# Attention step re-interleaved across Sync, Vector and Scalar (layer-norm statistics, turned-half add, weight evacuations); router scores in the FFN computed with a joined hi/lo weight tile

A Trainium2 kernel in raw Bass, reviewed for correctness before it was run.

## The reference

~~~python
import numpy as np
import jax
import jax.numpy as jnp
def _softmax(x, axis=-1):
    return jax.nn.softmax(x, axis=axis)
def _gelu(x):
    return jax.nn.gelu(x, approximate=True)
def _silu(x):
    return jax.nn.silu(x)
def _sigmoid(x):
    return jax.nn.sigmoid(x)
def _layernorm(x, axis=-1, eps=1e-05):
    m = jnp.mean(x, axis=axis, keepdims=True)
    v = jnp.var(x, axis=axis, keepdims=True)
    return (x - m) / jnp.sqrt(v + eps)
def _scatter_add(tgt, idx, src, axis=0):
    return tgt.at[idx].add(src)
def _segment_sum(src, seg, n):
    return jax.ops.segment_sum(src, seg, n)
kernel_name = 'mk_xattn_ffn_d1_seqx_r2_4f4bd9'
def setup_inputs(seed: int=0):
    np.random.seed(seed)
    _w = jnp.asarray
    def _rec_inputs():
        import jax
        import jax.numpy as jnp
        _rk = jax.random.key(seed)
        x = -0.000125 + 0.9999 * jax.random.normal(jax.random.fold_in(_rk, 1), (8, 512, 2048), jnp.float32)
        _lenS = 512 - jax.random.randint(jax.random.fold_in(_rk, 7), (8,), 0, max(1, 512 // 4) + 1, jnp.int32)
        _lenS2 = 512 - jax.random.randint(jax.random.fold_in(_rk, 8), (8,), 0, max(1, 512 // 4) + 1, jnp.int32)
        _ctx_4096P = jax.random.normal(jax.random.fold_in(_rk, 11), (8, 16, 2048), jnp.float32)
        _ctx_4096c = jax.random.dirichlet(jax.random.fold_in(_rk, 511), 0.3 * jnp.ones((16,), jnp.float32), (8, 512))
        _ctx_4096t = jnp.einsum('bsk,bkd->bsd', _ctx_4096c, _ctx_4096P)
        _ctx_4096t = _ctx_4096t * jax.lax.rsqrt(jnp.mean(jnp.square(_ctx_4096t)) + 1e-12) * 0.953939
        ctx_4096 = -1.52775e-05 + 0.999936 * (_ctx_4096t + 0.3 * jax.random.normal(jax.random.fold_in(_rk, 611), (8, 512, 2048), jnp.float32))
        return (x, ctx_4096)
    x, ctx_4096 = _rec_inputs()
    def _L0_xattn_setup():
        import jax, jax.numpy as jnp
        import numpy as np
        H = 8
        C = 2
        def _autocorrelation(Q, K, V):
            B, L, D = Q.shape
            d = D // H
            q = Q.reshape(B, L, H, d).transpose(0, 2, 1, 3)
            k = K.reshape(B, L, H, d).transpose(0, 2, 1, 3)
            v = V.reshape(B, L, H, d).transpose(0, 2, 1, 3)
            qf = jnp.fft.fft(q, axis=2)
            kf = jnp.fft.fft(k, axis=2)
            corr = jnp.fft.ifft(qf * jnp.conj(kf), axis=2).real
            topk = int(C * np.log(L))
            w, idx = jax.lax.top_k(corr.transpose(0, 1, 3, 2), topk)
            w = jax.nn.softmax(w, axis=-1)
            pos = jnp.arange(L)[:, None]
            out = jnp.zeros_like(v)
            for i in range(topk):
                g = jnp.minimum(idx[:, :, None, :, i] + pos, L - 1)
                out = out + w[:, :, None, :, i] * jnp.take_along_axis(v, g, axis=2)
            return out.transpose(0, 2, 1, 3).reshape(B, L, D)
        key = jax.random.key(seed)
        k1, k2, k3 = jax.random.split(key, 3)
        B, L, D = (16, 256, 2048)
        Q = jax.random.normal(k1, (B, L, D), dtype=jnp.float32)
        K = jax.random.normal(k2, (B, L, D), dtype=jnp.float32)
        V = jax.random.normal(k3, (B, L, D), dtype=jnp.float32)
        return {'Q': Q, 'K': K, 'V': V}
    _L0_xattn_all = _L0_xattn_setup()
    _L0_xattn_in = {k: v for k, v in _L0_xattn_all.items() if k in ()}
    del _L0_xattn_all
    def _L0_ffn_setup():
        import jax, jax.numpy as jnp
        import numpy as np
        IN_F = 2048
        OUT_F = 2048
        RANK = 8
        NUM_EXPERTS = 64
        TOP_K = 16
        ROUTER_DIM = 16
        ALPHA = 32
        SCALING = ALPHA / TOP_K
        BOTTLENECK = NUM_EXPERTS * RANK
        key = jax.random.key(seed)
        ks = jax.random.split(key, 5)
        x = jax.random.normal(ks[0], (4, 2048, IN_F), dtype=jnp.float32)
        bound_a = float(np.sqrt(6.0 / IN_F))
        A_w = jax.random.uniform(ks[1], (BOTTLENECK, IN_F), jnp.float32, -bound_a, bound_a)
        B_w = jax.random.normal(ks[2], (OUT_F, BOTTLENECK), dtype=jnp.float32) * 0.02
        Wq_w = jax.random.normal(ks[3], (ROUTER_DIM, IN_F), dtype=jnp.float32) * 0.02
        keys = jax.random.normal(ks[4], (NUM_EXPERTS, ROUTER_DIM), dtype=jnp.float32) * 0.01
        return {'x': x, 'A_w': A_w, 'B_w': B_w, 'Wq_w': Wq_w, 'keys': keys}
    _L0_ffn_all = _L0_ffn_setup()
    _L0_ffn_in = {k: v for k, v in _L0_ffn_all.items() if k in ('A_w', 'B_w', 'Wq_w', 'keys')}
    del _L0_ffn_all
    return {'x': x, 'ctx_4096': ctx_4096, 'L0_ffn_A_w': _L0_ffn_in['A_w'], 'L0_ffn_B_w': _L0_ffn_in['B_w'], 'L0_ffn_Wq_w': _L0_ffn_in['Wq_w'], 'L0_ffn_keys': _L0_ffn_in['keys']}
def reference(x, ctx_4096, L0_ffn_A_w, L0_ffn_B_w, L0_ffn_Wq_w, L0_ffn_keys):
    import jax
    import jax.numpy as jnp
    def _L0_xattn_ref(Q, K, V):
        import jax, jax.numpy as jnp
        import numpy as np
        H = 8
        C = 2
        def _autocorrelation(Q, K, V):
            B, L, D = Q.shape
            d = D // H
            q = Q.reshape(B, L, H, d).transpose(0, 2, 1, 3)
            k = K.reshape(B, L, H, d).transpose(0, 2, 1, 3)
            v = V.reshape(B, L, H, d).transpose(0, 2, 1, 3)
            qf = jnp.fft.fft(q, axis=2)
            kf = jnp.fft.fft(k, axis=2)
            corr = jnp.fft.ifft(qf * jnp.conj(kf), axis=2).real
            topk = int(C * np.log(L))
            w, idx = jax.lax.top_k(corr.transpose(0, 1, 3, 2), topk)
            w = jax.nn.softmax(w, axis=-1)
            pos = jnp.arange(L)[:, None]
            out = jnp.zeros_like(v)
            for i in range(topk):
                g = jnp.minimum(idx[:, :, None, :, i] + pos, L - 1)
                out = out + w[:, :, None, :, i] * jnp.take_along_axis(v, g, axis=2)
            return out.transpose(0, 2, 1, 3).reshape(B, L, D)
        return _autocorrelation(Q, K, V)
    def _L0_ffn_ref(x, A_w, B_w, Wq_w, keys):
        import jax, jax.numpy as jnp
        import numpy as np
        IN_F = 2048
        OUT_F = 2048
        RANK = 8
        NUM_EXPERTS = 64
        TOP_K = 16
        ROUTER_DIM = 16
        ALPHA = 32
        SCALING = ALPHA / TOP_K
        BOTTLENECK = NUM_EXPERTS * RANK
        q = jnp.einsum('bsd,rd->bsr', x, Wq_w)
        scores = jnp.einsum('bsr,er->bse', q, keys)
        top_vals, top_idx = jax.lax.top_k(scores, TOP_K)
        top_w = jax.nn.softmax(top_vals, axis=-1)
        gate = jnp.sum(jax.nn.one_hot(top_idx, NUM_EXPERTS, dtype=top_w.dtype) * top_w[..., None], axis=-2)
        z = jnp.einsum('bsd,nd->bsn', x, A_w)
        z = z.reshape(*z.shape[:-1], NUM_EXPERTS, RANK)
        z_gated = (z * gate[..., None]).reshape(*z.shape[:-2], BOTTLENECK)
        out = jnp.einsum('bsn,on->bso', z_gated, B_w) * SCALING
        return out
    x = x + _L0_xattn_ref(_layernorm(x, axis=-1), ctx_4096, ctx_4096)
    x = x + _L0_ffn_ref(_layernorm(x, axis=-1), L0_ffn_A_w, L0_ffn_B_w, L0_ffn_Wq_w, L0_ffn_keys)
    return x
_drawn_inputs = setup_inputs
def setup_inputs(seed=0):
    import zlib
    import numpy as np
    out = dict(_drawn_inputs(seed))
    spreads = {}
    factors = {}
    for name, (base, spread) in spreads.items():
        noise = np.random.default_rng([zlib.crc32(name.encode()), seed]).standard_normal(out[name].shape)
        drawn = base * np.exp(spread * noise) if base else spread * noise
        out[name] = jnp.asarray(drawn.astype(out[name].dtype))
    for name, factor in factors.items():
        out[name] = (out[name] * factor).astype(out[name].dtype)
    return out
~~~

## The kernel before

This version passed the check below.

Parts that the change does not touch are left out, as marked.

~~~python
from contextlib import ExitStack
import numpy as np
import concourse.bass as bass
from concourse import mybir
F32 = mybir.dt.float32
F32R = mybir.dt.float32r
ALU = mybir.AluOpType
ACT = mybir.ActivationFunctionType
B, L, D = 8, 512, 2048
P = 128
CH = 512
GPB = D // CH
GROUPS = B * GPB
LT = L // P
CT = CH // P
TOPK = 12
NEG = -3.0e38
EPS = 1e-5
NFFN, EXPERTS, RANK, RDIM, TOPE = 512, 64, 8, 16, 16
SCALING = 2.0
TOKENS = B * L
TT = TOKENS // P
KD = D // P
KN = NFFN // P
def transform_tables():
    H = L // 2
# ... lines 27 to 105 left out
def attention_phase(nc, sems, x, ctx, tables, x2, rstd2, shift2):
    with ExitStack() as st:
        def sb(name, shape, dt=F32):
            return st.enter_context(nc.sbuf_tensor(name, shape, dt))
        def ps(name, shape):
            return st.enter_context(nc.psum_tensor(name, shape, F32))
        def sem(name):
            return sems.enter_context(nc.semaphore(name))
# ... lines 114 to 204 left out
        W_BLOCKS = (2, 3, 0, 1)
# ... lines 206 to 221 left out
        def _(sp):
            def whole(buf):
                return buf[:, 0].rearrange("p j c -> p (j c)") if buf is v_cyc else buf[:].rearrange("p j c -> p (j c)")
            for j, buf in enumerate((pick, e, v_cyc, xr)):
                sp.dma_start(whole(buf), x[0, j * P:(j + 1) * P, :]).then_inc(start_loaded, 16)
            def load_xq(k, r, off):
                sp.dma_start(xq[:], at_group(x_t, k, r, off)).then_inc(xq_loaded, 16)
            def load_v(k, r, off, last_used):
# ... lines 230 to 233 left out
                last = ctx[bass.ds(k + later, 1), L - 1:L, q * CH:(q + 1) * CH].rearrange("o p c -> (o p) c")
                sp.dma_start(v_last[:], last.broadcast_to((P, CH))).then_inc(v_loaded, 16)
            load_v(-1, 2, 0, None)
            load_xq(-1, 2, 0)
# ... lines 238 to 241 left out
            sp.dma_start(v_cyc[:, 1].rearrange("p n c -> p (n c)"), tables["wts"]).then_inc(tables_loaded, 16)
            sp.wait_ge(stat_used, 1)
            sp.dma_start(pick[:].rearrange("p n c -> p (n c)"), tables["back"]).then_inc(tables_loaded, 16)
            def body(k, r, a, b, c, f):
                i = 4 * k + 2 + r
                def stat_pair(m):
                    if has_stats(k, r):
                        for h in range(2):
                            n = stat_at(k, r, 2 * m + h)
                            if not (m < 1 and r == 0):
                                sp.wait_ge(stat_used, n)
                            tile, q = (8 * r + 2 * m + h) // GPB, (2 * m + h) % GPB
                            sp.dma_start(stat_in[:, h, :], x[bass.ds(k + 1, 1), tile * P:(tile + 1) * P, q * CH:(q + 1) * CH]
                                         .rearrange("o p c -> (o p) c")).then_inc(stat_loaded[h], 16)
                if has_stats(k, r) and r == 0:
                    sp.wait_ge(x_norm_ready, 2 * (k + 1))
                stat_pair(0)
                if f:
                    sp.wait_ge(pair_ready, pair_q(i, 1) + 1)
                    load_xq(k, r, 1)
                stat_pair(1)
                stat_pair(2)
                if f:
                    sp.wait_ge(v_twisted, 2 * i + 2)
                    load_v(k, r, 1, i + 1)
                stat_pair(3)
                if c:
                    sp.wait_ge(x2_stat, LT * (i - 1))
                    sp.dma_start(x2_t[:, bass.ds(LT * k, LT), r * CH:(r + 1) * CH], xr[:]).then_inc(stored, 16)
                if b:
                    if c:
                        sp.wait_ge(stored, 16 * (i - 1))
                    else:
                        sp.wait_ge(x_norm_ready, 2)
                    sp.dma_start(xr[:], at_group(x_t, k, r, -1)).then_inc(xr_loaded, 16)
            steps(sp, body)
            sp.wait_ge(stored, 16 * GROUPS)
        @block.tensor
        def _(pe):
            def fwd_mm(out, n, rhs, start, stop):
                return nc.tensor.matmul(out[:], fwd[:, n, :], rhs, start=start, stop=stop)
            def split_mm(out, lhs_hi, lhs_lo, rhs_hi, rhs_lo, start, stop):
                nc.tensor.matmul(out, lhs_hi, rhs_hi, start=start, stop=False)
                nc.tensor.matmul(out, lhs_hi, rhs_lo, start=False, stop=False)
                return nc.tensor.matmul(out, lhs_lo, rhs_hi, start=False, stop=stop)
            pe.wait_ge(tables_loaded, 16 * 6)
            def body(k, r, a, b, c, f):
                i = 4 * k + 2 + r
                if a:
                    pe.wait_ge(v_folded, i + 1)
                    for n in range(4):
# ... lines 293 to 295 left out
                        for h in range(2):
                            last = fwd_mm(bank, 2 * n + h, v_fold[:, 2 * (n // 2) + h, :], h == 0, h == 1)
                        last.then_inc(evac_ready, 1)
                for n in range(2):
                    if a:
# ... lines 301 to 307 left out
                        for h in range(2):
                            last = fwd_mm(bank[1], 4 * n + 2 + h, src[:, h, :], h == 0, h == 1)
                        last.then_inc(pair_ready, 1)
                    if b:
                        pe.wait_ge(w_folded, 3 * CT * i)
# ... lines 313 to 378 left out
                def out(h):
# ... lines 380 to 382 left out
                    for part, rows in enumerate(((0, 2, 5, 7), (1, 3, 4, 6))):
                        for n, row in enumerate(rows):
                            t = 8 * h + 4 * part + n
                            last = split_mm(pair_ps[h][part][:], back_hi[:, t, :], back_lo[:, t, :],
                                            r_hi[:, row, :], r_lo[:, row, :], n == 0, n == 3)
                    last.then_inc(pair_ready, 1)
                for h in range(2):
                    if a:
# ... lines 391 to 395 left out
        def _(dve):
            held = [0]
            def hold(sem_, value):
                dve.wait_ge(sem_, value)
                nc.vector.memset(pace[:, held[0] % 32:held[0] % 32 + 1], 0.0)
                held[0] += 1
            def norm_begin(bn, tmp, step, n):
                mv, ve = tmp[0], tmp[1]
                for j in range(LT):
                    nc.vector.bn_aggr(mv[:, j, :], bn[:, j, :, :].rearrange("p g s -> p (g s)")).then_inc(step, 1)
                dve.wait_ge(step, 9 * n + 4)
                nc.vector.tensor_scalar(ve[:, :, 0], mv[:, :, 1], EPS, None, ALU.add).then_inc(step, 1)
            def norm_end(tmp, step, sqrt_done, n, scale, shift_, ready):
                mv, ve, sd, t = tmp
                y0, t = sd[:, :, 1], t[:, :, 0]
# ... lines 411 to 417 left out
                dve.wait_ge(step, 9 * n + 8)
                nc.vector.tensor_scalar(t, t, -0.5, 1.5, ALU.mult, ALU.add).then_inc(step, 1)
                dve.wait_ge(step, 9 * n + 9)
                nc.vector.tensor_tensor(scale[:, cols], t, y0, ALU.mult).then_inc(ready, 1)
                dve.wait_ge(ready, 2 * n + 1)
                nc.vector.scalar_tensor_tensor(shift_[:, cols], mv[:, :, 0], -1.0, scale[:, cols],
                                               ALU.mult, ALU.mult).then_inc(ready, 1)
            def low_half(n, buf, slot, row):
                dve.wait_ge(hi_done, n + 1)
                nc.vector.tensor_tensor(buf[:, row, :], prod[:, slot, 0, :],
                                        (p_hi if buf is p_lo else r_hi)[:, row, :].bitcast(F32), ALU.subtract).then_inc(lo_done, 1)
            def products(blocks, half, slot_of, pair, spec_of, buf, spec_wait, weights, between):
                count = 2 * len(blocks)
                for n in range(count):
                    blk = blocks[n // 2]
                    c_ps, s_ps = pair_ps[(n // 2) % 2]
                    c_v, s_v = spec_of(blk)
                    if n % 2 == 0:
                        dve.wait_ge(pair_ready, pair(n // 2) + 1)
                        spec_wait(blk)
                    slot = slot_of(n)
                    if not (isinstance(half(n), int) and half(n) < 3):
                        dve.wait_ge(lo_done, half(n) - 2)
                    first_v, second_v = (c_v, s_v) if n % 2 == 0 else (s_v, c_v)
                    if not weights and n % 2 == 1:
# ... lines 443 to 445 left out
                        if weights and blk < 2:
                            nc.vector.scalar_tensor_tensor(prod[:, slot, 0, :], c_ps[:], 1.0, first_v, ALU.add, ALU.mult)
                        else:
                            nc.vector.tensor_tensor(prod[:, slot, 0, :], c_ps[:], first_v, ALU.mult)
                        op = nc.vector.tensor_tensor(prod[:, slot, 1, :], s_ps[:], second_v, ALU.mult)
                    op.then_inc(prod_ready, 1)
                    if n >= 2:
                        low_half(half(n - 2), buf, slot_of(n - 2), 2 * blocks[n // 2 - 1] + n % 2)
                    between(n)
                for n in range(count - 2, count):
                    low_half(half(n), buf, slot_of(n), 2 * blocks[n // 2] + n % 2)
            dve.wait_ge(start_loaded, 16 * LT)
            for j, buf in enumerate((pick, e, v_cyc, xr)):
                for q in range(GPB):
                    op = nc.vector.bn_stats(bn_x[:, j, q, :], buf[:, 0, q, :] if buf is v_cyc else buf[:, q, :])
            op.then_inc(stat_used, 1)
            dve.wait_ge(stat_used, 1)
            norm_begin(bn_x, norm_x, x_norm_step, 0)
            norm_end(norm_x, x_norm_step, x_sqrt_done, 0, rstd, shift, x_norm_ready)
            dve.wait_ge(tables_loaded, 16 * 6)
            dve.wait_ge(tables_split, 3)
            nc.vector.tensor_tensor(lags_lo[:], v_neg[:, 0:2, :], lags_hi[:].bitcast(F32), ALU.subtract).then_inc(tables_split, 1)
            for lo, hi, src in ((wts_lo, wts_hi, v_cyc[:, 1]), (back_lo, back_hi, pick)):
                nc.vector.tensor_tensor(lo[:].rearrange("p n m -> p (n m)"), src[:].rearrange("p n c -> p (n c)"),
                                        hi[:].rearrange("p n m -> p (n m)").bitcast(F32), ALU.subtract).then_inc(tables_split, 1)
            def body(k, r, a, b, c, f):
                i = 4 * k + 2 + r
                cyc, cyc_before = r % 2, (r + 1) % 2
                def stat_pair(m):
                    if has_stats(k, r):
                        for h in range(2):
                            tile, q = (8 * r + 2 * m + h) // GPB, (2 * m + h) % GPB
                            dve.wait_ge(stat_loaded[h], 16 * (8 * k + 4 * r + m + 1))
                            nc.vector.bn_stats(bn_x[:, tile, q, :], stat_in[:, h, :]).then_inc(stat_used, 1)
                def weights_low(tiles):
                    for l in tiles:
                        if b:
                            dve.wait_ge(evac_done, evac_wt(i, l) + 1)
                            nc.vector.tensor_tensor(w_lo[l], evac_ps[l % 2][:], w_hi[:, l, :].bitcast(F32),
                                                    ALU.subtract).then_inc(w_lo_done, 1)
                weights_low((0, 1))
                if not a:
                    weights_low((2, 3))
                if a:
                    products((0, 1), lambda n: half_p(i, n), lambda n: slot_p(i, n), lambda n: pair_q(i, n),
                             lambda blk: (v_cyc[:, cyc, 2 * blk, :], v_cyc[:, cyc, 2 * blk + 1, :]), p_lo,
                             lambda blk: dve.wait_ge(evac_done, evac_cyc(i, 2 * blk + 1) + 1), False,
                             lambda n: weights_low((2, 3)) if n == 2 else None)
                    dve.wait_ge(prod_ready, half_p(i, 3) + 1)
                    nc.vector.scalar_tensor_tensor(v_cyc[0:1, cyc, 0, :], v_last[0:1, :], float(L), v_cyc[0:1, cyc, 0, :],
                                                   ALU.mult, ALU.add).then_inc(dc_done, 1)
                    if not b:
                        nc.vector.memset(pace[:, 32:33], 0.0).then_inc(pair_done, 2)
                stat_pair(0)
                if c:
                    for h in range(2):
                        dve.wait_ge(lag_ready, lag_flip(i, h) + 1)
                        nc.vector.tensor_tensor(xr[:, 3 - h, :], lag_ps[h][:], xr[:, 3 - h, :], ALU.add).then_inc(flip_used, 1)
                def x2_statistics():
                    dve.wait_ge(pair_done, 2 * i)
                    for j in range(LT):
                        if j == 2:
                            dve.wait_ge(flip_used, 2 * (i - 1))
                        nc.vector.bn_stats(bn_x2[:, j, r, :], xr[:, j, :]).then_inc(x2_stat, 1)
                    if r == 3:
                        hold(x2_stat, LT * (i - 1))
                        norm_begin(bn_x2, norm_x2, x2_norm_step, k)
                stat_pair(1)
                if b:
                    dve.wait_ge(dc_done, i)
                    def spec_wait(blk):
                        if blk >= 2:
                            dve.wait_ge(evac_done, evac_neg(i - 1, 2 * (blk - 2) + 1) + 1)
                    def between(n):
                        if n == 1:
                            stat_pair(2)
                        if n == 5:
                            stat_pair(3)
                            if has_stats(k, r) and r == 1:
                                hold(stat_used, 16 * k + 17)
                                norm_begin(bn_x, norm_x, x_norm_step, k + 1)
                    products(W_BLOCKS, lambda n: half_r(i, n), lambda n: slot_r(i, n), lambda n: pair_w(i, n),
                             lambda blk: ((v_cyc[:, cyc_before, 2 * blk, :], v_cyc[:, cyc_before, 2 * blk + 1, :]) if blk < 2
                                          else (v_neg[:, 2 * blk - 4, :], v_neg[:, 2 * blk - 3, :])), r_lo,
                             spec_wait, True, between)
                if c:
                    x2_statistics()
                if b:
                    if has_stats(k, r) and r == 1:
                        norm_end(norm_x, x_norm_step, x_sqrt_done, k + 1, rstd, shift, x_norm_ready)
                if a:
                    def sums(t, second):
                        even, odd = lag_ps[t % 2][:, 0:L // 2], e[:, t, L // 2:L]
                        if not second:
                            dve.wait_ge(odd_copied, CT * i + t + 1)
                            op = nc.vector.tensor_tensor(e[:, t, 0:L // 2], even, odd, ALU.add)
# ... lines 542 to 564 left out
                    def choose(t):
                        dve.wait_ge(exp_done, exp_at(i, t, True))
                        nc.vector.reciprocal(inv_sum[:, t:t + 1], exp_sum[:, t:t + 1]).then_inc(inv_done, 1)
                        dve.wait_ge(topk_step, topk_at(i, t, 5))
# ... lines 569 to 596 left out
        def _(act):
# ... lines 598 to 610 left out
            def weigh(i, t):
                act.wait_ge(inv_done, CT * i + t + 1)
                act.wait_ge(picked, CT * i + t + 1)
                nc.scalar.activation(e[:, t, :], e[:, t, :], ACT.Copy, scale=inv_sum[:, t:t + 1]).then_inc(weighted, 1)
            def high_half(n, buf, slot, row):
                act.wait_ge(sum_ready, n + 1)
                nc.scalar.activation(buf[:, row, :], prod[:, slot, 0, :], ACT.Copy).then_inc(hi_done, 1)
            def evac(n, dst, src):
                act.wait_ge(evac_ready, n + 1)
                nc.scalar.activation(dst, src[:], ACT.Copy).then_inc(evac_done, 1)
            def sqrt(tmp, step, done, n):
                act.wait_ge(step, 9 * n + 5)
                nc.scalar.activation(tmp[2][:, :, 0], tmp[1][:, :, 0], ACT.Sqrt).then_inc(done, 1)
# ... lines 624 to 632 left out
            def body(k, r, a, b, c, f):
                i = 4 * k + 2 + r
                if a:
                    if b:
                        act.wait_ge(prod_ready, half_p(i, 0))
                    else:
                        act.wait_ge(tables_split, 6)
                    for n in (0, 1):
                        evac(evac_cyc(i, n), v_cyc[:, r % 2, n, :], evac_ps[n % 2])
                if b:
                    for t in (2, 3):
                        weigh(i - 1, t)
                if a:
                    for n in (2, 3):
                        evac(evac_cyc(i, n), v_cyc[:, r % 2, n, :], evac_ps[n % 2])
                for part in ((0, 1), (2, 3)):
                    if b:
                        for l in part:
                            evac(evac_wt(i, l), w_hi[:, l, :], evac_ps[l % 2])
                    if a:
                        for n in part:
                            high_half(half_p(i, n), p_hi, slot_p(i, n), n)
                if b:
                    if c:
                        act.wait_ge(pair_ready, pair_o(i - 1, 1) + 1)
                for n in range(12):
                    if b and n in (0, 1, 2, 3, 4, 5, 7, 9):
                        m = n if n < 6 else (n + 5) // 2
                        high_half(half_r(i, m), r_hi, slot_r(i, m), 2 * W_BLOCKS[m // 2] + m % 2)
                        if m == 5 and has_stats(k, r) and r == 1:
                            sqrt(norm_x, x_norm_step, x_sqrt_done, k + 1)
                    elif a and n in (6, 8, 10, 11):
                        m = (n - 6) // 2 if n < 11 else 3
                        if b:
                            act.wait_ge(prod_ready, half_r(i, 2 * (m // 2) + 1) + 1)
                        if m == 3 and f:
                            norm_inputs(k, r, 1)
                        evac(evac_neg(i, m), v_neg[:, m, :], evac_ps[m % 2])
                def odd_copies(tiles):
                    for t in tiles:
                        act.wait_ge(lag_ready, lag_corr(i, t) + 1)
                        nc.scalar.activation(e[:, t, L // 2:L], lag_ps[t % 2][:, L // 2:L], ACT.Copy).then_inc(odd_copied, 1)
                if a:
                    odd_copies((0, 1))
                if f:
                    norm(k, r, 1, range(LT))
                    halves(i + 1)
                if c and r == 3:
                    sqrt(norm_x2, x2_norm_step, x2_sqrt_done, k)
                if a:
                    odd_copies((2, 3))
                def big_exp(t):
                    act.wait_ge(topk_step, topk_at(i, t, 2))
                    nc.scalar.activation(e[:, t, :], e[:, t, :], ACT.Exp, bias=neg_max[:, t:t + 1]).then_inc(exp_done, 1)
                def top_exp(t):
                    act.wait_ge(topk_step, topk_at(i, t, 3))
# ... lines 689 to 707 left out
        def _(pool):
            def fold_v(g):
                pool.wait_ge(v_loaded, 32 * g + 32)
                nc.gpsimd.tensor_tensor(v_fold[:, 0:2, :], v[:, 0:2, :], v[:, 2:4, :], ALU.add)
                nc.gpsimd.tensor_tensor(v_fold[:, 2:4, :], v[:, 0:2, :], v[:, 2:4, :], ALU.subtract).then_inc(v_folded, 1)
            def fold_q(g):
                pool.wait_ge(normed, LT * g + LT)
                nc.gpsimd.tensor_tensor(q_sum[:], xq[:, 0:2, :], xq[:, 2:4, :], ALU.add)
                nc.gpsimd.tensor_tensor(xq[:, 0:2, :], xq[:, 0:2, :], xq[:, 2:4, :], ALU.subtract).then_inc(q_folded, 1)
            def shift_v(g):
                pool.wait_ge(v_folded, g + 1)
# ... lines 719 to 735 left out
            def fold_w(i, t):
                pool.wait_ge(weighted, CT * i + t + 1)
                up, down = e[:, t, 1:L // 2], e[:, t, L // 2 + 1:L]
                nc.gpsimd.tensor_tensor(pick[:, t, 1:L // 2], up, down, ALU.add).then_inc(w_folded, 1)
                nc.gpsimd.tensor_tensor(pick[:, t, L // 2 + 1:L], up, down, ALU.subtract).then_inc(w_folded, 1)
                nc.gpsimd.tensor_copy(pick[:, t, 0:L:L // 2], e[:, t, L // 2::-(L // 2)]).then_inc(w_folded, 1)
            nc.gpsimd.memset(zero[:], 0.0).then_inc(prod_added, 1)
# ... lines 743 to 765 left out
def ffn_phase(nc, sems, x2, a_w, b_w, wq_w, keys, tables, rstd2, shift2, out):
    with ExitStack() as st:
        def sb(name, shape, dt=F32):
            return st.enter_context(nc.sbuf_tensor(name, shape, dt))
        def ps(name, shape):
            return st.enter_context(nc.psum_tensor(name, shape, F32))
        def sem(name):
            return sems.enter_context(nc.semaphore(name))
        RING = 4
        a_hi, a_lo = sb("a_hi", [P, KD, NFFN], F32R), sb("a_lo", [P, KD, NFFN], F32R)
        b_hi, b_lo = sb("b_hi", [P, KN, D], F32R), sb("b_lo", [P, KN, D], F32R)
        wqk_hi, wqk_lo = sb("wqk_hi", [P, KD, EXPERTS], F32R), sb("wqk_lo", [P, KD, EXPERTS], F32R)
        ident2, keys_sb, keys_t = sb("ident2", [P, P]), sb("keys_sb", [EXPERTS, RDIM]), sb("keys_t", [RDIM, EXPERTS])
        rows = [sb(f"rows{n}", [P, D]) for n in range(RING)]
        xn = sb("xn", [P, D])
        xt_hi, xt_lo = sb("xt_hi", [P, KD, P], F32R), sb("xt_lo", [P, KD, P], F32R)
        zg = sb("zg", [P, NFFN])
        zt_hi, zt_lo = sb("zt_hi", [P, KN, P], F32R), sb("zt_lo", [P, KN, P], F32R)
        best, best_neg, best_exp = sb("best", [P, TOPE]), sb("best_neg", [P, 1]), sb("best_exp", [P, TOPE])
        gate_sum, gate_inv = sb("gate_sum", [P, 1]), sb("gate_inv", [P, 1])
        rest, score_exp, gate = sb("rest", [P, EXPERTS]), sb("score_exp", [P, EXPERTS]), sb("gate", [P, EXPERTS])
        pace2 = sb("pace2", [P, 32])
        tp_ps = [ps(f"tp{n}", [P, 4, P]) for n in range(2)]
        z_ps, sc_ps, zt_ps = ps("z", [P, NFFN]), ps("scores", [P, NFFN]), ps("zt", [P, KN, P])
        out_ps = [ps(f"out{n}", [P, 512]) for n in range(2)]
        small_loaded, out_stored = sem("small_loaded"), sem("out_stored")
        rows_loaded = [sem(f"rows_loaded{n}") for n in range(RING)]
        keys_turned, keys_copied, wqk_hi_done = sem("keys_turned"), sem("keys_copied"), sem("wqk_hi_done")
        xn_ready, tp_ready, tp_hi, tp_lo = sem("xn_ready"), sem("tp_ready"), sem("tp_hi"), sem("tp_lo")
        sc_ready, route_step, gate_exp = sem("sc_ready"), sem("route_step"), sem("gate_exp")
        gate_step, gate_ready = sem("gate_step"), sem("gate_ready")
        z_ready, zg_ready, zt_ready, zt_hi_done, zt_lo_done = (
            sem("z_ready"), sem("zg_ready"), sem("zt_ready"), sem("zt_hi_done"), sem("zt_lo_done"))
        out_ready, out_taken = sem("out_ready"), sem("out_taken")
        STAGES = 2 * KN
        x2_rows = x2.rearrange("b l d -> (b l) d").rearrange("(t p) d -> t p d", p=P)
# ... lines 802 to 829 left out
        def _(sp):
# ... lines 831 to 844 left out
            def body(k, r, a, b, f):
                u = RING * k + 1 + r
                if b:
                    sp.wait_ge(out_taken, out_place(u - 1, 3) + 1)
                    sp.dma_start(out_rows[bass.ds(u - 1, 1)].rearrange("o p d -> (o p) d"), rows[r][:]).then_inc(out_stored, 16)
                if b and not isinstance(k, int):
# ... lines 851 to 855 left out
        def _(pe):
            def split_mm(dst, lhs_hi, lhs_lo, rhs_hi, rhs_lo, start, stop):
                nc.tensor.matmul(dst, lhs_hi, rhs_hi, start=start, stop=False)
                nc.tensor.matmul(dst, lhs_hi, rhs_lo, start=False, stop=False)
                return nc.tensor.matmul(dst, lhs_lo, rhs_hi, start=False, stop=stop)
            def transposes(n, q, src):
                if not (isinstance(n, int) and n < 2):
                    pe.wait_ge(tp_lo, n - 1)
                for m in range(4):
                    last = nc.tensor.transpose(tp_ps[q % 2][:, m, :], src[:, (4 * q + m) * P:(4 * q + m + 1) * P], ident2[:])
                last.then_inc(tp_ready, 1)
            pe.wait_ge(small_loaded, 16 * 3)
            nc.tensor.transpose(zt_ps[0:RDIM, 0, 0:EXPERTS], keys_sb[:], ident2[0:EXPERTS, 0:EXPERTS]).then_inc(keys_turned, 1)
            pe.wait_ge(keys_copied, 1)
            for h in range(2):
                for m in range(KD // 2):
                    kt = h * (KD // 2) + m
                    last = nc.tensor.matmul(out_ps[h][:, m * EXPERTS:(m + 1) * EXPERTS], xn[0:RDIM, kt * P:(kt + 1) * P],
                                            keys_t[:], start=True, stop=True)
                last.then_inc(out_ready, 1)
            for s in range(STAGES):
                wait_rows(pe, 0, s)
                for q in range(4):
                    transposes(tp_stage(s, q), q, rows[s % RING])
            def body(k, r, a, b, f):
                u = RING * k + 1 + r
                if a:
                    pe.wait_ge(tp_hi, tp_tile(u, 3) + 1)
                    pe.wait_ge(tp_lo, tp_tile(u, 3) + 1)
                    if b:
                        pe.wait_ge(gate_ready, u)
                    else:
                        pe.wait_ge(wqk_hi_done, 2)
                        pe.wait_ge(out_taken, 2)
                    for kt in range(KD):
                        last = split_mm(sc_ps[:, 0:EXPERTS], xt_hi[:, kt, :], xt_lo[:, kt, :],
                                        wqk_hi[:, kt, :], wqk_lo[:, kt, :], kt == 0, kt == KD - 1)
                    last.then_inc(sc_ready, 1)
                if b:
                    pe.wait_ge(zg_ready, u)
                    for m in range(KN):
                        last = nc.tensor.transpose(zt_ps[:, m, :], zg[:, m * P:(m + 1) * P], ident2[:])
                    last.then_inc(zt_ready, 1)
                if a:
                    for kt in range(KD):
                        last = split_mm(z_ps[:], xt_hi[:, kt, :], xt_lo[:, kt, :], a_hi[:, kt, :], a_lo[:, kt, :],
                                        kt == 0, kt == KD - 1)
                    last.then_inc(z_ready, 1)
                def tile_transposes(q):
                    if f:
# ... lines 906 to 908 left out
                def out_bank(q):
                    if b:
                        pe.wait_ge(out_taken, out_place(u - 1, q) - 1)
                        for m in range(KN):
                            cols = slice(q * 512, (q + 1) * 512)
                            last = split_mm(out_ps[q % 2][:], zt_hi[:, m, :], zt_lo[:, m, :],
                                            b_hi[:, m, cols], b_lo[:, m, cols], m == 0, m == KN - 1)
                        last.then_inc(out_ready, 1)
                tile_transposes(0)
                tile_transposes(1)
# ... lines 919 to 929 left out
        def _(dve):
            held = [0]
            def hold(sem_, value):
                dve.wait_ge(sem_, value)
                nc.vector.memset(pace2[:, held[0] % 32:held[0] % 32 + 1], 0.0)
                held[0] += 1
            def low(n, dst, hi, src):
                dve.wait_ge(tp_hi, n + 1)
                nc.vector.tensor_tensor(dst, src[:], hi.bitcast(F32), ALU.subtract).then_inc(tp_lo, 1)
            dve.wait_ge(keys_turned, 1)
            nc.vector.tensor_copy(keys_t[:], zt_ps[0:RDIM, 0, 0:EXPERTS]).then_inc(keys_copied, 1)
            for h in range(2):
                dve.wait_ge(wqk_hi_done, h + 1)
                part = slice(h * (KD // 2), (h + 1) * (KD // 2))
                nc.vector.tensor_tensor(wqk_lo[:, part, :], out_ps[h][:].rearrange("p (m e) -> p m e", e=EXPERTS),
                                        wqk_hi[:, part, :].bitcast(F32), ALU.subtract).then_inc(out_taken, 1)
            for s in range(STAGES):
                for q in range(4):
                    hi, lo = (part_of_weights(w, s, q) for w in ((a_hi, b_hi), (a_lo, b_lo)))
                    low(tp_stage(s, q), lo, hi, tp_ps[q % 2])
            def body(k, r, a, b, f):
                u = RING * k + 1 + r
                if b:
                    dve.wait_ge(zt_hi_done, u)
                    nc.vector.tensor_tensor(zt_lo[:], zt_ps[:], zt_hi[:].bitcast(F32), ALU.subtract).then_inc(zt_lo_done, 1)
                if a:
                    scores = sc_ps[:, 0:EXPERTS]
                    hold(sc_ready, u + 1)
                    nc.vector.max(best[:, 0:8], scores).then_inc(route_step, 1)
                    dve.wait_ge(route_step, 5 * u + 1)
                    nc.vector.tensor_scalar(best_neg[:], best[:, 0:1], -1.0, None, ALU.mult).then_inc(route_step, 1)
                    nc.vector.match_replace(rest[:], best[:, 0:8], scores, NEG).then_inc(route_step, 1)
                    hold(route_step, 5 * u + 3)
                    nc.vector.max(best[:, 8:16], rest[:]).then_inc(route_step, 1)
                    hold(route_step, 5 * u + 4)
                    nc.vector.match_replace(rest[:], best[:, 8:16], rest[:], NEG).then_inc(route_step, 1)
                    dve.wait_ge(gate_exp, 2 * u + 2)
                    nc.vector.reciprocal(gate_inv[:], gate_sum[:]).then_inc(gate_step, 1)
                    dve.wait_ge(gate_step, 2 * u + 1)
                    dve.wait_ge(route_step, 5 * u + 5)
                    nc.vector.tensor_scalar(gate[:], rest[:], NEG, gate_inv[:], ALU.is_equal, ALU.mult).then_inc(gate_step, 1)
                    dve.wait_ge(gate_step, 2 * u + 2)
                    nc.vector.tensor_tensor(gate[:], gate[:], score_exp[:], ALU.mult).then_inc(gate_ready, 1)
                    dve.wait_ge(gate_ready, u + 1)
                    dve.wait_ge(z_ready, u + 1)
                    if b:
                        dve.wait_ge(zt_ready, u)
                    nc.vector.tensor_tensor(zg[:].rearrange("p (e r) -> p e r", r=RANK),
                                            z_ps[:].rearrange("p (e r) -> p e r", r=RANK),
                                            gate[:].unsqueeze(2).broadcast_to((P, EXPERTS, RANK)), ALU.mult).then_inc(zg_ready, 1)
                def tile_low(q):
                    if f:
                        part = slice(4 * q, 4 * q + 4)
                        low(tp_tile(u + 1, q), xt_lo[:, part, :], xt_hi[:, part, :], tp_ps[q % 2])
                def add_out(q):
                    if b:
                        cols = slice(q * 512, (q + 1) * 512)
                        dve.wait_ge(out_ready, out_place(u - 1, q) + 1)
                        nc.vector.scalar_tensor_tensor(rows[r][:, cols], out_ps[q % 2][:], SCALING, rows[r][:, cols],
                                                       ALU.mult, ALU.add).then_inc(out_taken, 1)
                tile_low(0)
                tile_low(1)
# ... lines 992 to 999 left out
        def _(act):
            def high(n, dst, src):
                act.wait_ge(tp_ready, n + 1)
                nc.scalar.activation(dst, src[:], ACT.Copy).then_inc(tp_hi, 1)
            for h in range(2):
                act.wait_ge(out_ready, h + 1)
                nc.scalar.activation(wqk_hi[:, h * (KD // 2):(h + 1) * (KD // 2), :],
                                     out_ps[h][:].rearrange("p (m e) -> p m e", e=EXPERTS), ACT.Copy).then_inc(wqk_hi_done, 1)
            for s in range(STAGES):
                for q in range(4):
                    high(tp_stage(s, q), part_of_weights((a_hi, b_hi), s, q), tp_ps[q % 2])
            wait_rows(act, 0, STAGES)
            def body(k, r, a, b, f):
# ... lines 1013 to 1017 left out
                if b:
                    act.wait_ge(zt_ready, u)
                    act.wait_ge(out_ready, out_place(u - 2, 3) + 1)
                    nc.scalar.activation(zt_hi[:], zt_ps[:], ACT.Copy).then_inc(zt_hi_done, 1)
                if a:
                    act.wait_ge(route_step, 5 * u + 3)
                    if b:
                        act.wait_ge(gate_ready, u)
                    nc.scalar.activation(score_exp[:], sc_ps[:, 0:EXPERTS], ACT.Exp, bias=best_neg[:]).then_inc(gate_exp, 1)
                    act.wait_ge(route_step, 5 * u + 4)
                    nc.scalar.activation(best_exp[:], best[:], ACT.Exp, bias=best_neg[:], accum_out=gate_sum[:]).then_inc(gate_exp, 1)
                if f:
                    for q in range(4):
                        if q == 0 and a:
                            act.wait_ge(z_ready, u + 1)
# ... lines 1033 to 1036 left out
def build_program(nc, x, ctx, a_w, b_w, wq_w, keys, tables, out):
    with ExitStack() as sems, nc.sbuf_tensor("rstd2", [P, TT], F32) as rstd2, nc.sbuf_tensor("shift2", [P, TT], F32) as shift2:
        attention_phase(nc, sems, x, ctx, tables, out, rstd2, shift2)
        ffn_phase(nc, sems, out, a_w, b_w, wq_w, keys, tables, rstd2, shift2, out)
_INS = ["x", "ctx_4096", "L0_ffn_A_w", "L0_ffn_B_w", "L0_ffn_Wq_w", "L0_ffn_keys"]
def kernel(**inputs):
# ... lines 1043 to 1048 left out
    for name in _INS:
        a = _np.ascontiguousarray(inputs[name])
        arrays[f"in_{name}_dram"] = a
        args.append(nc.dram_tensor(f"in_{name}_dram", a.shape, _mybir.dt.from_np(a.dtype), kind="ExternalInput").ap())
    for name, a in transform_tables().items():
        arrays[f"table_{name}_dram"] = a
        tabs[name] = nc.dram_tensor(f"table_{name}_dram", a.shape, _mybir.dt.float32, kind="ExternalInput").ap()
    out = nc.dram_tensor("out_0_dram", (B, L, D), _mybir.dt.float32, kind="ExternalOutput").ap()
# ... lines 1057 to 1060 left out
~~~

## The change

The attention step spreads the next batch's statistics, the add of the turned output half and the square root over different points of the pipeline, so that Vector and Scalar wait less on loads and on each other. Scalar evacuates all four weight tiles before rounding the query products, and Vector takes the weights' low parts just before its first low half. In the FFN, the router weights' high and low parts sit side by side in `wqk`, so two matmuls per K tile replace three. The two column halves are then added into an SBUF `scores` tile, which frees the PSUM bank earlier.

~~~diff
--- before.py
+++ after.py
@@ -259,12 +259,12 @@
                 if f:
                     sp.wait_ge(pair_ready, pair_q(i, 1) + 1)
                     load_xq(k, r, 1)
                 stat_pair(1)
-                stat_pair(2)
                 if f:
                     sp.wait_ge(v_twisted, 2 * i + 2)
                     load_v(k, r, 1, i + 1)
+                stat_pair(2)
                 stat_pair(3)
                 if c:
                     sp.wait_ge(x2_stat, LT * (i - 1))
                     sp.dma_start(x2_t[:, bass.ds(LT * k, LT), r * CH:(r + 1) * CH], xr[:]).then_inc(stored, 16)
@@ -425,9 +425,9 @@
             def low_half(n, buf, slot, row):
                 dve.wait_ge(hi_done, n + 1)
                 nc.vector.tensor_tensor(buf[:, row, :], prod[:, slot, 0, :],
                                         (p_hi if buf is p_lo else r_hi)[:, row, :].bitcast(F32), ALU.subtract).then_inc(lo_done, 1)
-            def products(blocks, half, slot_of, pair, spec_of, buf, spec_wait, weights, between):
+            def products(blocks, half, slot_of, pair, spec_of, buf, spec_wait, weights, before_low, between):
                 count = 2 * len(blocks)
                 for n in range(count):
                     blk = blocks[n // 2]
                     c_ps, s_ps = pair_ps[(n // 2) % 2]
@@ -448,8 +448,9 @@
                         else:
                             nc.vector.tensor_tensor(prod[:, slot, 0, :], c_ps[:], first_v, ALU.mult)
                         op = nc.vector.tensor_tensor(prod[:, slot, 1, :], s_ps[:], second_v, ALU.mult)
                     op.then_inc(prod_ready, 1)
+                    before_low(n)
                     if n >= 2:
                         low_half(half(n - 2), buf, slot_of(n - 2), 2 * blocks[n // 2 - 1] + n % 2)
                     between(n)
                 for n in range(count - 2, count):
@@ -482,23 +483,23 @@
                         if b:
                             dve.wait_ge(evac_done, evac_wt(i, l) + 1)
                             nc.vector.tensor_tensor(w_lo[l], evac_ps[l % 2][:], w_hi[:, l, :].bitcast(F32),
                                                     ALU.subtract).then_inc(w_lo_done, 1)
+                stat_pair(0)
                 weights_low((0, 1))
                 if not a:
                     weights_low((2, 3))
                 if a:
                     products((0, 1), lambda n: half_p(i, n), lambda n: slot_p(i, n), lambda n: pair_q(i, n),
                              lambda blk: (v_cyc[:, cyc, 2 * blk, :], v_cyc[:, cyc, 2 * blk + 1, :]), p_lo,
                              lambda blk: dve.wait_ge(evac_done, evac_cyc(i, 2 * blk + 1) + 1), False,
-                             lambda n: weights_low((2, 3)) if n == 2 else None)
+                             lambda n: weights_low((2, 3)) if n == 2 else None, lambda n: None)
                     dve.wait_ge(prod_ready, half_p(i, 3) + 1)
                     nc.vector.scalar_tensor_tensor(v_cyc[0:1, cyc, 0, :], v_last[0:1, :], float(L), v_cyc[0:1, cyc, 0, :],
                                                    ALU.mult, ALU.add).then_inc(dc_done, 1)
                     if not b:
                         nc.vector.memset(pace[:, 32:33], 0.0).then_inc(pair_done, 2)
-                stat_pair(0)
-                if c:
+                def add_turned():
                     for h in range(2):
                         dve.wait_ge(lag_ready, lag_flip(i, h) + 1)
                         nc.vector.tensor_tensor(xr[:, 3 - h, :], lag_ps[h][:], xr[:, 3 - h, :], ALU.add).then_inc(flip_used, 1)
                 def x2_statistics():
@@ -509,31 +510,34 @@
                         nc.vector.bn_stats(bn_x2[:, j, r, :], xr[:, j, :]).then_inc(x2_stat, 1)
                     if r == 3:
                         hold(x2_stat, LT * (i - 1))
                         norm_begin(bn_x2, norm_x2, x2_norm_step, k)
-                stat_pair(1)
+                if c and not b:
+                    add_turned()
                 if b:
                     dve.wait_ge(dc_done, i)
                     def spec_wait(blk):
                         if blk >= 2:
                             dve.wait_ge(evac_done, evac_neg(i - 1, 2 * (blk - 2) + 1) + 1)
                     def between(n):
-                        if n == 1:
+                        if n == 3:
+                            if c:
+                                add_turned()
+                            stat_pair(1)
+                        if n == 5:
                             stat_pair(2)
-                        if n == 5:
-                            stat_pair(3)
-                            if has_stats(k, r) and r == 1:
-                                hold(stat_used, 16 * k + 17)
-                                norm_begin(bn_x, norm_x, x_norm_step, k + 1)
                     products(W_BLOCKS, lambda n: half_r(i, n), lambda n: slot_r(i, n), lambda n: pair_w(i, n),
                              lambda blk: ((v_cyc[:, cyc_before, 2 * blk, :], v_cyc[:, cyc_before, 2 * blk + 1, :]) if blk < 2
                                           else (v_neg[:, 2 * blk - 4, :], v_neg[:, 2 * blk - 3, :])), r_lo,
-                             spec_wait, True, between)
+                             spec_wait, True, lambda n: None, between)
+                stat_pair(3)
+                if has_stats(k, r) and r == 1:
+                    hold(stat_used, 16 * k + 17)
+                    norm_begin(bn_x, norm_x, x_norm_step, k + 1)
                 if c:
                     x2_statistics()
-                if b:
-                    if has_stats(k, r) and r == 1:
-                        norm_end(norm_x, x_norm_step, x_sqrt_done, k + 1, rstd, shift, x_norm_ready)
+                if has_stats(k, r) and r == 1:
+                    norm_end(norm_x, x_norm_step, x_sqrt_done, k + 1, rstd, shift, x_norm_ready)
                 if a:
                     def sums(t, second):
                         even, odd = lag_ps[t % 2][:, 0:L // 2], e[:, t, L // 2:L]
                         if not second:
@@ -644,37 +648,39 @@
                         weigh(i - 1, t)
                 if a:
                     for n in (2, 3):
                         evac(evac_cyc(i, n), v_cyc[:, r % 2, n, :], evac_ps[n % 2])
-                for part in ((0, 1), (2, 3)):
-                    if b:
-                        for l in part:
-                            evac(evac_wt(i, l), w_hi[:, l, :], evac_ps[l % 2])
-                    if a:
-                        for n in part:
-                            high_half(half_p(i, n), p_hi, slot_p(i, n), n)
+                if b:
+                    for l in range(LT):
+                        evac(evac_wt(i, l), w_hi[:, l, :], evac_ps[l % 2])
+                if a:
+                    for n in range(4):
+                        high_half(half_p(i, n), p_hi, slot_p(i, n), n)
                 if b:
                     if c:
                         act.wait_ge(pair_ready, pair_o(i - 1, 1) + 1)
                 for n in range(12):
                     if b and n in (0, 1, 2, 3, 4, 5, 7, 9):
                         m = n if n < 6 else (n + 5) // 2
                         high_half(half_r(i, m), r_hi, slot_r(i, m), 2 * W_BLOCKS[m // 2] + m % 2)
-                        if m == 5 and has_stats(k, r) and r == 1:
-                            sqrt(norm_x, x_norm_step, x_sqrt_done, k + 1)
                     elif a and n in (6, 8, 10, 11):
                         m = (n - 6) // 2 if n < 11 else 3
                         if b:
                             act.wait_ge(prod_ready, half_r(i, 2 * (m // 2) + 1) + 1)
-                        if m == 3 and f:
+                        if m == 3 and f and not (has_stats(k, r) and r == 1):
                             norm_inputs(k, r, 1)
                         evac(evac_neg(i, m), v_neg[:, m, :], evac_ps[m % 2])
                 def odd_copies(tiles):
                     for t in tiles:
                         act.wait_ge(lag_ready, lag_corr(i, t) + 1)
                         nc.scalar.activation(e[:, t, L // 2:L], lag_ps[t % 2][:, L // 2:L], ACT.Copy).then_inc(odd_copied, 1)
-                if a:
-                    odd_copies((0, 1))
+                if has_stats(k, r) and r == 1:
+                    sqrt(norm_x, x_norm_step, x_sqrt_done, k + 1)
+                if a:
+                    odd_copies((0,))
+                    if has_stats(k, r) and r == 1:
+                        norm_inputs(k, r, 1)
+                    odd_copies((1,))
                 if f:
                     norm(k, r, 1, range(LT))
                     halves(i + 1)
                 if c and r == 3:
@@ -773,27 +779,28 @@
             return sems.enter_context(nc.semaphore(name))
         RING = 4
         a_hi, a_lo = sb("a_hi", [P, KD, NFFN], F32R), sb("a_lo", [P, KD, NFFN], F32R)
         b_hi, b_lo = sb("b_hi", [P, KN, D], F32R), sb("b_lo", [P, KN, D], F32R)
-        wqk_hi, wqk_lo = sb("wqk_hi", [P, KD, EXPERTS], F32R), sb("wqk_lo", [P, KD, EXPERTS], F32R)
+        wqk = sb("wqk", [P, KD, 2, EXPERTS], F32R)
         ident2, keys_sb, keys_t = sb("ident2", [P, P]), sb("keys_sb", [EXPERTS, RDIM]), sb("keys_t", [RDIM, EXPERTS])
         rows = [sb(f"rows{n}", [P, D]) for n in range(RING)]
         xn = sb("xn", [P, D])
         xt_hi, xt_lo = sb("xt_hi", [P, KD, P], F32R), sb("xt_lo", [P, KD, P], F32R)
         zg = sb("zg", [P, NFFN])
         zt_hi, zt_lo = sb("zt_hi", [P, KN, P], F32R), sb("zt_lo", [P, KN, P], F32R)
         best, best_neg, best_exp = sb("best", [P, TOPE]), sb("best_neg", [P, 1]), sb("best_exp", [P, TOPE])
         gate_sum, gate_inv = sb("gate_sum", [P, 1]), sb("gate_inv", [P, 1])
+        scores, scores_lo = sb("scores", [P, EXPERTS]), sb("scores_lo", [P, EXPERTS])
         rest, score_exp, gate = sb("rest", [P, EXPERTS]), sb("score_exp", [P, EXPERTS]), sb("gate", [P, EXPERTS])
         pace2 = sb("pace2", [P, 32])
         tp_ps = [ps(f"tp{n}", [P, 4, P]) for n in range(2)]
-        z_ps, sc_ps, zt_ps = ps("z", [P, NFFN]), ps("scores", [P, NFFN]), ps("zt", [P, KN, P])
+        z_ps, sc_ps, zt_ps = ps("z", [P, NFFN]), ps("score_sums", [P, NFFN]), ps("zt", [P, KN, P])
         out_ps = [ps(f"out{n}", [P, 512]) for n in range(2)]
         small_loaded, out_stored = sem("small_loaded"), sem("out_stored")
         rows_loaded = [sem(f"rows_loaded{n}") for n in range(RING)]
         keys_turned, keys_copied, wqk_hi_done = sem("keys_turned"), sem("keys_copied"), sem("wqk_hi_done")
         xn_ready, tp_ready, tp_hi, tp_lo = sem("xn_ready"), sem("tp_ready"), sem("tp_hi"), sem("tp_lo")
-        sc_ready, route_step, gate_exp = sem("sc_ready"), sem("route_step"), sem("gate_exp")
+        sc_ready, sc_summed, route_step, gate_exp = sem("sc_ready"), sem("sc_summed"), sem("route_step"), sem("gate_exp")
         gate_step, gate_ready = sem("gate_step"), sem("gate_ready")
         z_ready, zg_ready, zt_ready, zt_hi_done, zt_lo_done = (
             sem("z_ready"), sem("zg_ready"), sem("zt_ready"), sem("zt_hi_done"), sem("zt_lo_done"))
         out_ready, out_taken = sem("out_ready"), sem("out_taken")
@@ -882,15 +889,17 @@
                 if a:
                     pe.wait_ge(tp_hi, tp_tile(u, 3) + 1)
                     pe.wait_ge(tp_lo, tp_tile(u, 3) + 1)
                     if b:
-                        pe.wait_ge(gate_ready, u)
+                        pe.wait_ge(sc_summed, 2 * u)
                     else:
                         pe.wait_ge(wqk_hi_done, 2)
                         pe.wait_ge(out_taken, 2)
                     for kt in range(KD):
-                        last = split_mm(sc_ps[:, 0:EXPERTS], xt_hi[:, kt, :], xt_lo[:, kt, :],
-                                        wqk_hi[:, kt, :], wqk_lo[:, kt, :], kt == 0, kt == KD - 1)
+                        nc.tensor.matmul(sc_ps[:, 0:2 * EXPERTS], xt_hi[:, kt, :], wqk[:, kt, :, :].rearrange("p s e -> p (s e)"),
+                                         start=kt == 0, stop=False)
+                        last = nc.tensor.matmul(sc_ps[:, 0:EXPERTS], xt_lo[:, kt, :], wqk[:, kt, 0, :],
+                                                start=False, stop=kt == KD - 1)
                     last.then_inc(sc_ready, 1)
                 if b:
                     pe.wait_ge(zg_ready, u)
                     for m in range(KN):
@@ -940,10 +949,10 @@
             nc.vector.tensor_copy(keys_t[:], zt_ps[0:RDIM, 0, 0:EXPERTS]).then_inc(keys_copied, 1)
             for h in range(2):
                 dve.wait_ge(wqk_hi_done, h + 1)
                 part = slice(h * (KD // 2), (h + 1) * (KD // 2))
-                nc.vector.tensor_tensor(wqk_lo[:, part, :], out_ps[h][:].rearrange("p (m e) -> p m e", e=EXPERTS),
-                                        wqk_hi[:, part, :].bitcast(F32), ALU.subtract).then_inc(out_taken, 1)
+                nc.vector.tensor_tensor(wqk[:, part, 1, :], out_ps[h][:].rearrange("p (m e) -> p m e", e=EXPERTS),
+                                        wqk[:, part, 0, :].bitcast(F32), ALU.subtract).then_inc(out_taken, 1)
             for s in range(STAGES):
                 for q in range(4):
                     hi, lo = (part_of_weights(w, s, q) for w in ((a_hi, b_hi), (a_lo, b_lo)))
                     low(tp_stage(s, q), lo, hi, tp_ps[q % 2])
@@ -952,14 +961,17 @@
                 if b:
                     dve.wait_ge(zt_hi_done, u)
                     nc.vector.tensor_tensor(zt_lo[:], zt_ps[:], zt_hi[:].bitcast(F32), ALU.subtract).then_inc(zt_lo_done, 1)
                 if a:
-                    scores = sc_ps[:, 0:EXPERTS]
-                    hold(sc_ready, u + 1)
-                    nc.vector.max(best[:, 0:8], scores).then_inc(route_step, 1)
+                    dve.wait_ge(sc_ready, u + 1)
+                    nc.vector.tensor_copy(scores_lo[:], sc_ps[:, EXPERTS:2 * EXPERTS]).then_inc(sc_summed, 1)
+                    dve.wait_ge(sc_summed, 2 * u + 1)
+                    nc.vector.tensor_tensor(scores[:], sc_ps[:, 0:EXPERTS], scores_lo[:], ALU.add).then_inc(sc_summed, 1)
+                    hold(sc_summed, 2 * u + 2)
+                    nc.vector.max(best[:, 0:8], scores[:]).then_inc(route_step, 1)
                     dve.wait_ge(route_step, 5 * u + 1)
                     nc.vector.tensor_scalar(best_neg[:], best[:, 0:1], -1.0, None, ALU.mult).then_inc(route_step, 1)
-                    nc.vector.match_replace(rest[:], best[:, 0:8], scores, NEG).then_inc(route_step, 1)
+                    nc.vector.match_replace(rest[:], best[:, 0:8], scores[:], NEG).then_inc(route_step, 1)
                     hold(route_step, 5 * u + 3)
                     nc.vector.max(best[:, 8:16], rest[:]).then_inc(route_step, 1)
                     hold(route_step, 5 * u + 4)
                     nc.vector.match_replace(rest[:], best[:, 8:16], rest[:], NEG).then_inc(route_step, 1)
@@ -1002,9 +1014,9 @@
                 act.wait_ge(tp_ready, n + 1)
                 nc.scalar.activation(dst, src[:], ACT.Copy).then_inc(tp_hi, 1)
             for h in range(2):
                 act.wait_ge(out_ready, h + 1)
-                nc.scalar.activation(wqk_hi[:, h * (KD // 2):(h + 1) * (KD // 2), :],
+                nc.scalar.activation(wqk[:, h * (KD // 2):(h + 1) * (KD // 2), 0, :],
                                      out_ps[h][:].rearrange("p (m e) -> p m e", e=EXPERTS), ACT.Copy).then_inc(wqk_hi_done, 1)
             for s in range(STAGES):
                 for q in range(4):
                     high(tp_stage(s, q), part_of_weights((a_hi, b_hi), s, q), tp_ps[q % 2])
@@ -1022,9 +1034,9 @@
                 if a:
                     act.wait_ge(route_step, 5 * u + 3)
                     if b:
                         act.wait_ge(gate_ready, u)
-                    nc.scalar.activation(score_exp[:], sc_ps[:, 0:EXPERTS], ACT.Exp, bias=best_neg[:]).then_inc(gate_exp, 1)
+                    nc.scalar.activation(score_exp[:], scores[:], ACT.Exp, bias=best_neg[:]).then_inc(gate_exp, 1)
                     act.wait_ge(route_step, 5 * u + 4)
                     nc.scalar.activation(best_exp[:], best[:], ACT.Exp, bias=best_neg[:], accum_out=gate_sum[:]).then_inc(gate_exp, 1)
                 if f:
                     for q in range(4):
~~~

## The check

The check is the build for the chip, then a run in the instruction-level simulator with its race detector on. The run must end, and the outputs must be finite and agree with the reference within bounds. The ways it can end:

A. it passes
B. a data race: two accesses to the same memory (SBUF, PSUM or DRAM) that nothing orders, a PSUM bank conflict among them
C. a semaphore race: a wait that different increments can meet, or an increment or clear that is not ordered with a wait and can change what the wait sees
D. deadlock or hang: instructions wait on each other for ever, whether the build finds the cycle, the simulator stops, or the run times out
E. NaN or inf turns up in an output or on the way
F. wrong values: finite, but they differ from the reference by more than the check allows
G. a read of memory that was never written or still holds another tile's data, or an access out of bounds
H. the build refuses the kernel: no space, an operand or instruction that the hardware rules do not allow, or a check of the builder such as low-precision accumulation
I. the chip stops the program with an error

## The review, before the run

**Query products against weight evacuation (deadlock).** Scalar now runs `evac_wt` 0..3 before any `high_half(half_p…)`. Vector's `low_half(0)` at n=2 needs those high halves. Tile 2 reuses `evac_ps[0]`, so Tensor needs the low part of tile 0, which `weights_low((0, 1))` supplies before the products. Tiles 2 and 3 are consumed by `before_low(2)`, ahead of `low_half(0)`. With the old `between` position this would be a cycle; with `before_low` it is closed. Both calls pass the two callbacks in signature order.

**Statistics ring.** `stat_in` has two slots. Vector consumes pairs 0, 1, 2, 3 in the order Sync loads them.
- Pair 1's load needs pair 0 used, now at the top of the body.
- Pair 2's load now follows the `v_twisted` wait, and Vector takes pair 2 at n=5. The old code already took pair 3, behind the same wait, at n=5, so no new dependency arises.
- The count before `norm_begin` is 1 + 16(k+1) = 16k+17, as held.
- Pairs 1 and 2 sit inside `if b`. The old code already had pairs 2 and 3 there, so `has_stats` implies `b`.

**Square root and norm.** For r=1, Scalar finishes all eight r halves and the four `evac_neg`, then waits for `norm_begin`. Vector reaches `norm_begin` after the products, which need nothing that Scalar issues after those. `norm_inputs` waits for `norm_end`; Scalar has issued the sqrt and odd copy 0 by then. For r=1, `f` coincides with `has_stats` (k = 0..6), so the call is neither lost nor doubled.

**Turned add.** `add_turned` moves to n=3 of the weight products. It needs `lag_flip`, which the old code obtained before any weight product. Products n=0..3 must not need anything from Tensor that sits behind `flip_used`. The correlations that reuse `lag_ps` appear to be issued in the closing `for h in range(2)` loop, beside `out(h)`, after the weight pairs. That code and its `flip_used` wait are not shown, so this is the place deserving least trust. The last step (c without b) calls it separately. `x2_statistics` still waits `flip_used, 2 * (i - 1)` before rows 2 and 3, and the store waits `x2_stat`.

**Router PSUM.** The first matmul at kt=0 starts columns 0:128. The xt_lo matmul adds into 0:64 with start false, after those bits are set. Nothing else starts a group in that bank. Columns 64:128 never see stop=True themselves. The Trainium skill's PSUM page says the last-matmul flag has no effect on hardware, and the closing matmul lies in the same bank. A stricter group check is a small risk.

**Router semaphores.** Each u adds 2 to `sc_summed`: 2u+1 after the copy and 2u+2 after the sum. Tensor waits `2 * u` before overwriting. Only Vector reads `sc_ps` now, so dropping `gate_ready` there is sound; z and zg keep `zg_ready`.

**`scores` reuse.** Scalar reads it after `route_step, 5 * u + 3`, which follows the sum. Vector waits `gate_exp, 2 * u + 2` before leaving u, so the next write is ordered after Scalar's read. `scores_lo` has its own read-after-write wait.

**Setup of `wqk`.** Scalar writes slot 0 and Vector slot 1; each Vector read waits `wqk_hi_done`. Tensor waits both counts at 2.

**Space and names.** The FFN holds about 201 KiB per partition, below 208, and seven PSUM banks. The PSUM tensor is renamed, so `scores` is unique. The removed local `scores` leaves the outer tile visible.

**Numerics.** The same three split products are summed in another order; only rounding changes. A top-16 flip is very unlikely.

Chances: A 82%, B 4%, C 1%, D 7%, E 1%, F 2%, G 1%, H 2%, I 0%.
Forecast: A

## The result

The version passed the check.

## Why

The version passed, so the re-ordered waits form no cycle in the simulated run. The race detector found no unordered pair, and the values stayed in bounds. The shown lines account for most of this.

**Weight evacuations before the query products' high halves.** Scalar now runs `evac(evac_wt(i, l), w_hi[:, l, :], evac_ps[l % 2])` for four tiles, then `high_half(half_p(i, n), ...)`. Tiles 2 and 3 reuse the two `evac_ps` banks, so Vector must first take the low parts of tiles 0 and 1. `weights_low((0, 1))` does this before `products`, which means before any `low_half`.

Suppose those two low parts had been moved behind `low_half(0)`. Vector would then wait for `hi_done`, with the low parts later in its code. Scalar would wait in `evac_wt` 2, with the high half later in its code. If Tensor waits for the low part before it reuses the bank (its lines are left out), that closes a cycle. Not run.

**Statistics.** Each step with `has_stats` reads four pairs, in the order 0, 1, 2, 3 on both Sync and Vector. Pair 2's load now follows `sp.wait_ge(v_twisted, 2 * i + 2)`, and Vector takes it at n == 5. The version before, which passed, took pair 3 at that point behind the same wait. The hold counts correctly: one initial increment plus 16 per batch gives `16 * k + 17`.

**Square root.** On Vector, `norm_begin` now follows all eight weight products. On Scalar, `sqrt` now follows the twelve-way loop that holds all eight high halves. In the shown lines neither side waits for something placed later on the other.

`norm_inputs` at r == 1 prepares group 4k+4, which belongs to batch k+1, so it needs the new norm. The loop stands before `sqrt` in Scalar's code, and the clause `not (has_stats(k, r) and r == 1)` keeps the call out of it; a new call follows `odd_copies((0,))`. Without that clause, Scalar would wait for a norm whose square root it issues later, provided `norm_inputs` waits on `x_norm_ready` (its body is left out). Not run.

**Turned add.** `add_turned` runs at n == 3, or alone under `if c and not b`. `dve.wait_ge(flip_used, 2 * (i - 1))` still orders it before the statistics of rows 2 and 3. Tensor's order around `lag_ps` is left out; only the pass vouches for it.

**Router sums.** The kt == 0 matmul starts columns 0:128, and the second matmul adds into 0:64 with `start=False`. Columns 0:64 collect hi·hi and lo·hi, and columns 64:128 collect hi·lo: the same three products as before.

Vector copies the second half to `scores_lo` before adding. The Trainium skill's page "PSUM — Partial Sum Buffer" says that a Vector instruction with two PSUM inputs reads the second as zeros. A direct add of the two halves would have broken that rule.

`sc_summed` rises by two per tile. Tensor's `pe.wait_ge(sc_summed, 2 * u)` therefore covers both reads of the previous tile. No shown line of Scalar reads this bank any more.

**`scores`.** Scalar reads it after `route_step, 5 * u + 3`, which follows the sum. Vector waits for `gate_exp, 2 * u + 2` before it can reach the next tile's write.

The evidence does not settle the margin of the numeric check, nor what the re-ordering gained in time.

## On a chip

The same PSUM page reports that two engines on one bank and quadrant at the same time raise an error on the chip; the shown waits order Tensor and Vector on `sc_ps`, but the waits for `evac_ps`, `lag_ps` and `pair_ps` stand partly in lines left out. The skill's page on the Scalar engine gives measured errors of the table-based exp and sqrt, and nothing shown tells how close the check's bounds lie to such differences. No chip run is shown.

## The review in hindsight

The forecast was right. It was decided by tracing most of the moved waits: the evacuation order, the four statistics pairs, `norm_begin` against `sqrt`, and the `sc_summed` counts. The review also named the turned add as least certain, fairly, since Tensor's waits there are left out.

One step was wrong. The review says of `weights_low((2, 3))`: "With the old `between` position this would be a cycle". The shown lines give no such cycle. `low_half(0)` waits for a high half that stands on Scalar after `evac_wt` 3. That evacuation needs the low parts of tiles 0 and 1, which `weights_low((0, 1))` has already taken. Nothing shown on that path waits for the low parts of tiles 2 and 3, so the call that matters is `weights_low((0, 1))`. The new callback shows only an earlier release of the banks.

The review also passed over two points. It did not mention that the copy to `scores_lo` keeps the add at one PSUM input. It gave the order of `norm_inputs` after `sqrt`, and that the call is neither lost nor doubled, without saying that the new exclusion in the loop is what secures it.

## What to carry to other kernels

When an engine's work is regrouped, list for each reused bank which consumer must run before the refill, and check that this consumer stands, in its own engine's code, before any wait there for work that follows the refill. When a producer step moves later, as `sqrt` did, look for every call on the same engine that needs its result and check that it moved behind. When sums split over two PSUM column ranges are joined on Vector, bring one half to SBUF first, wait for that copy before the add, and count the new semaphore's increments per tile against the wait before the next overwrite.
